# A change to a kernel

A Trainium2 kernel in raw Bass. Each change is traced through the code before it is run; then its result is given, and at the end why.

## The inputs

From the reference program:

~~~python
kernel_name = 'mk_gnn_resnorm_d4_gnn_r32_d0b686'
~~~

The reference program's inputs, by name, type and shape:

~~~text
x: float32 [3125, 256]
src: int32 [50000]
dst: int32 [50000]
edge_attr_3: float32 [50000, 3]
edge_weight: float32 [50000]
L0_gnn_weight: float32 [512, 256]
L0_gnn_bias: float32 [256]
L1_gnn_W: float32 [256, 256]
L1_gnn_a_src: float32 [8, 32]
L1_gnn_a_dst: float32 [8, 32]
L1_gnn_edge_W: float32 [256, 3]
L1_gnn_edge_b: float32 [256]
L1_gnn_bias: float32 [256]
L2_gnn_W_gcn: float32 [256, 64]
L2_gnn_b_gcn: float32 [64]
L2_gnn_g0: float32 [64]
L2_gnn_beta0: float32 [64]
L2_gnn_W1: float32 [64, 256]
L2_gnn_a_src1: float32 [4, 64]
L2_gnn_a_dst1: float32 [4, 64]
L2_gnn_b1: float32 [256]
L2_gnn_g1: float32 [256]
L2_gnn_beta1: float32 [256]
L2_gnn_W2: float32 [256, 256]
L2_gnn_a_src2: float32 [4, 64]
L2_gnn_a_dst2: float32 [4, 64]
L2_gnn_b2: float32 [256]
L2_gnn_g2: float32 [256]
L2_gnn_beta2: float32 [256]
L3_gnn_l0_w1: float32 [256, 256]
L3_gnn_l0_b1: float32 [256]
L3_gnn_l0_g1: float32 [256]
L3_gnn_l0_be1: float32 [256]
L3_gnn_l0_w2: float32 [256, 256]
L3_gnn_l0_b2: float32 [256]
L3_gnn_l0_g2: float32 [256]
L3_gnn_l0_be2: float32 [256]
L3_gnn_l1_w1: float32 [256, 256]
L3_gnn_l1_b1: float32 [256]
L3_gnn_l1_g1: float32 [256]
L3_gnn_l1_be1: float32 [256]
L3_gnn_l1_w2: float32 [256, 256]
L3_gnn_l1_b2: float32 [256]
L3_gnn_l1_g2: float32 [256]
L3_gnn_l1_be2: float32 [256]
L3_gnn_l2_w1: float32 [256, 256]
L3_gnn_l2_b1: float32 [256]
L3_gnn_l2_g1: float32 [256]
L3_gnn_l2_be1: float32 [256]
L3_gnn_l2_w2: float32 [256, 256]
L3_gnn_l2_b2: float32 [256]
~~~

## The kernel

This version passes the check below. Parts that the changes do not touch are left out, as marked.

~~~python
from contextlib import ExitStack
import concourse.bass as bass
from concourse import mybir
P = 128
N = 3125
NT = 25
NP = NT * P
E = 50000
ET = 392
EB, EQ = 4, 98
S = ET + NT - 1
SB, SQ = 4, 104
UN, HU = 16, 8
# ... lines 14 to 22 left out
HOLD, GRP = 8, 5
# ... lines 24 to 33 left out
GW = 272
# ... lines 35 to 38 left out
L0H = 4
QUADS = ET // L0H
FIRST = 12
WT = NT + 1
WCOLS = [2048, NP - 2048]
W_ZERO = 1280
QU = 4
# ... lines 46 to 55 left out
AX = mybir.AxisListType
# ... lines 57 to 61 left out
def build(nc, a):
    with ExitStack() as ctx:
# ... lines 64 to 69 left out
        shared_sb = sb("shared_sb", [P, 5 * HU * GW])
# ... lines 71 to 89 left out
        counts = sb("counts", [P, S], F16)
        carry_d = sb("carry_d", [EQ, NC])
        src_x = sb("src_x", [P, S], I32)
        src_xf, adj_xf, adj_f, w_xf, w_sum = [early_sb[:, j * S:(j + 1) * S] for j in range(5)]
# ... lines 94 to 96 left out
        lo_hot = sb("lo_hot", [P, UN // QU, P], BF16)
        not_lo = sb("not_lo", [P, QU, NT], BF16)
        lane_t = sb("lane_t", [P, 1])
        drel = sb("drel", [P, S])
# ... lines 101 to 104 left out
        with_first = sb("with_first", [SQ, SB, P])
        with_last = sb("with_last", [SQ, SB, P])
# ... lines 107 to 112 left out
        ident = sb("ident", [P, P])
        before = sb("before", [P, P])
        ones = sb("ones", [P, P])
# ... lines 116 to 137 left out
        apart = flat_p[:, 2176:2176 + 2 * QU * P].rearrange("p (h e) -> p h e", h=2)
# ... lines 139 to 141 left out
        flat_a = accum[:, :, :].rearrange("p t w -> p (t w)")
# ... lines 143 to 162 left out
        first_keys, last_keys = flat_o[0:8, 1024:1024 + S], flat_o[0:8, 1440:1440 + S]
# ... lines 164 to 169 left out
        neigh_t = flat_a[:, 0:NT * D].rearrange("p (t c n) -> p t c n", t=NT, c=DC)
        neigh_w = flat_a[:, 0:2 * NP].rearrange("p (c n) -> p c n", c=DC)
        w_ring = [resid_sb[:, 0:3 * WCOLS[0]].rearrange("p (r n) -> p r n", r=3),
                  score_sb[:, NT * GW:NT * GW + 3 * WCOLS[1]].rearrange("p (r n) -> p r n", r=3)]
# ... lines 174 to 181 stand in the diff
        def edge_rows(j):
            return flat_k[0:EQ, j * EB * P:(j + 1) * EB * P].rearrange("p (b e) -> p b e", b=EB)
        adj_d, adj_s, adj_c, adj_p, adj_n = [edge_rows(j).bitcast(I32) for j in range(5)]
        adj_row, adj_m, adj_t = edge_rows(5), edge_rows(6), edge_rows(7)
        prev_i = flat_k[0:EQ, 8 * EB * P:8 * EB * P + 1].bitcast(I32)
        prev_f = flat_k[0:EQ, 8 * EB * P + EB:8 * EB * P + EB + 1]
        carry_j = flat_k[0:EQ, 8 * EB * P + 2 * EB:8 * EB * P + 2 * EB + 1]
        carry_at = flat_k[0:EQ, 8 * EB * P + 3 * EB:8 * EB * P + 3 * EB + 1].bitcast(I32)
        weights_l1 = flat_k[:, 3456:3456 + 2 * GW].rearrange("p (c w) -> p c w", c=2)
# ... lines 191 to 199 stand in the diff
        ends_at = onehot[:, :, :].rearrange("p u w -> p (u w)").bitcast(BF16)[:, 0:2 * CW].rearrange("p (r w) -> p r w", r=2)
        peak_n = score_sb[:, NT * GW + S * 8:NT * GW + S * 8 + NT * 8].rearrange("p (t h) -> p t h", t=NT)
# ... lines 202 to 211 left out
        own_tmp = shared_sb[:, 0:GRP * D].rearrange("p (t h d) -> p t h d", t=GRP, h=4)
        sums_t = resid_sb[:, 0:2 * NP].rearrange("p (c n) -> p c n", c=2)
        crest_gcn = flat_pk[0:EQ, 2240:2240 + 64]
        h_gin = shared_sb[:, 0:NT * 3 * D // 2].bitcast(BF16).rearrange("p (t m d) -> p t m d", t=NT, m=3)
        c_gin = shared_sb[:, NT * 3 * D // 2:NT * 3 * D // 2 + 2 * EQ].rearrange("p (c w) -> p c w", c=2)
# ... lines 217 to 222 stand in the diff
        t_lo1 = dram("t_lo1", (S + UN, P), BF16)
        t_lo = dram("t_lo", ((S + UN) // QU, P, P), BF16)
# ... lines 225 to 243 left out
        w_ready = sem("w_ready")
        dv = sem("dv")
# ... lines 246 to 252 stand in the diff
            return [(n + end, c) for n, c in names]
        def by_layer(name, *counts):
            return [(f"{name}{k}", c) for k, c in enumerate(counts)]
        turns = [(n, NT) for n in ("x2", "gcnt", "gatt1", "gatt2", "l2r", "x3", "gint0", "gint1")]
        dense = ("gcn", "gin0", "gin1", "gin2")
        parts = [(f"{c}{n}", 1 if c else (5 if n == "gcn" else NT)) for n in dense for c in ("", "c")]
# ... lines 259 to 263 left out
        shared = [runs("_tp", *turns), runs("_ev", *turns), runs("_mm", *products), runs("_ev", *products),
# ... lines 265 to 268 left out
                  by_layer("segs_done", 4, 4, 4), by_layer("lrelu", 1, 1, 1), by_layer("alpha_sub", 2, 2, 2), by_layer("exp", 3, 2, 2),
                  by_layer("scores", 1, 1, 1), by_layer("ln", NG, NG, NC, NG), by_layer("gin_z", NC, NC, NC), by_layer("gin_h", NC, NC), by_layer("norm", NG, NG, NC, NG),
# ... lines 271 to 277 stand in the diff
                  [("ld_" + n, 16) for n in ("w0", "w1", "gcn")], [("ld_gat1", 80)], [("ld_gat2", 16)] + by_layer("ld_gin", 32, 32, 32),
# ... lines 279 to 285 left out
        def done(name):
            if name not in stage:
                stage[name] = (sem("s_" + name), 0)
            return stage[name][0]
        def count(name, n):
            return done(name), stage[name][1] + n
# ... lines 292 to 330 left out
        def _(sp):
            def put(dst, src, s, **how):
                sp.dma_start(dst, src, **how).then_inc(s, 16)
            put(te_last_i[:, :, :], a["dst2"].rearrange("(b q) e -> q b e", b=EB)[:, :, P - 1:P], done("ld_last"), allow_slow_non_contiguous=True)
            put(adj_d, a["dst2"].rearrange("(q b) e -> q b e", b=EB), done("ld_adj"))
# ... lines 336 to 341 stand in the diff
            put(t_key[0:ET, :].rearrange("(q b) e -> q b e", b=EB), adj_t, done("key_out"))
            put(t_key[ET:S, :], no_key, done("key_out"))
            sp.wait_ge(*count("keys", 1))
            put(t_drel.rearrange("(b q) e -> q b e", b=SB), drow_b, done("key_out"))
            sp.wait_ge(*count("keys", 2))
            put(t_hi.rearrange("(b q) e -> q b e", b=SB), hi_b, done("rows_out"))
            put(t_lo1[0:S, :].rearrange("(b q) e -> q b e", b=SB), lo_rows, done("rows_out"))
            put(t_lo1[S:S + UN, :], lo_rows[0:UN, 0, :], done("rows_out"))
            def on_each(t, first, n):
                return t[bass.ds(first, n), :].rearrange("s e -> (s e)").unsqueeze(0).to_broadcast([P, n * P])
# ... lines 352 to 362 stand in the diff
            for i in range(S // UN + 1):
# ... lines 364 to 368 left out
            for part in range(2):
                first = 0 if part == 0 else WCOLS[0]
                for t in range(WT):
# ... lines 372 to 374 left out
                    elif part == 0:
                        sp.wait_ge(*count("w_landed", QUADS))
                    if t >= 3:
                        sp.wait_ge(*count("w_used", part * NT + t - 2))
                    rows_t = P if t < NT else EQ
                    put(w_ring[part][0:rows_t, t % 3, :], w_rows[t * P:t * P + rows_t, first:first + WCOLS[part]], w_in[3 * part + t % 3])
            def score_rows(k):
# ... lines 382 to 385 left out
                def load_lo(i, h):
                    sp.wait_ge(*count("lo_hot", (2 * (S // UN) + 1) * k + 2 * i + h + 1))
                    sp.sem_inc(done("sp_go"), 1)
                    sp.dma_start(lo_w[:, h, :, :], t_lo[bass.ds(i * (UN // QU) + 2 * h, 2), :, :].rearrange("k p e -> p k e")).then_inc(lo_in[h], 16)
# ... lines 390 to 392 left out
                if k > 0:
                    def fetch_hot(i, q, first=False):
                        if not first:
                            sp.wait_ge(*count("dst_mm", S // QU * k + 8 * i + q - 5))
                        sp.sem_inc(done("sp_go"), 1)
                        sp.dma_start(hot_b[:, q, :, :].rearrange("p n e -> p (n e)"),
                                     t_hot[bass.ds(8 * i + q, 1), :, :].rearrange("a p e -> p (a e)")).then_inc(hot_in[q], 16)
# ... lines 400 to 410 left out
                def keep(i, q):
                    sp.wait_ge(*count("hot_k", 4 * i + q + 2))
                    sp.sem_inc(done("sp_go"), 1)
                    sp.dma_start(t_hot[bass.ds(4 * i + q, 1), :, :].rearrange("a p e -> p (a e)"),
                                 hot_k[:, q % 2, :, :].rearrange("p n e -> p (n e)")).then_inc(hot_kept[q % 2], 16)
                def fetch(i, q):
                    sp.wait_ge(*count("hot_s", 4 * i + q + 1))
                    sp.sem_inc(done("sp_go"), 1)
                    for j, t in enumerate((t_hi, t_drel)):
                        sp.dma_start(wide[:, q, j, :], on_each(t, i * UN + q * QU, QU)).then_inc(wide_in[q], 16)
                def fetch_attr(i, q):
                    sp.wait_ge(*count("attr_clear", 1))
                    sp.wait_ge(*count("enc_free", 4 * i + q + 1))
                    sp.sem_inc(done("sp_go"), 1)
# ... lines 425 to 469 left out
            sp.wait_ge(*count("diag_clear", 1))
# ... lines 471 to 493 left out
            for g in range(NG):
                first, last = GRP * g, min(GRP * g + GRP, whole)
# ... lines 496 to 500 left out
        def _(pool):
            pool.memset(prev_i, -1).then_inc(done("carry_set"), 1)
            pool.memset(flat_a[:, 6400:6400 + D], 0.0).then_inc(done("zeroed"), 1)
            pool.iota(iota[:, :], [[1, CW]], 0, 0, allow_small_or_imprecise_dtypes=True).then_inc(done("iota"), 1)
            pool.iota(iota_p[:, :], [[0, 1]], 0, 1, allow_small_or_imprecise_dtypes=True).then_inc(done("iota"), 1)
            pool.memset(ones[:, :], 1.0).then_inc(done("iota"), 1)
            pool.memset(flat_a[:, 5376:6400], 0.0).then_inc(done("zeroed"), 1)
            pool.wait_ge(*count("te", 1))
            for to, source, landing in ((key_i, a["dst2"], "key_rows"), (srow_i, a["src2"], "src_rows"), (attr_g, a["attr"], "attr_rows")):
                for b in range(SB):
                    pool.indirect_dma_start(to[:, b, :], None, source, bass.IndirectOffsetOnAxis(ap=te_i[:, b:b + 1], axis=0)).then_inc(done(landing), 16)
            pool.sem_inc(done("hot_s"), UN // QU)
            pool.wait_ge(*count("carry_at", 1))
            pool.indirect_dma_start(x_carry, None, a["x_pad"], bass.IndirectOffsetOnAxis(ap=carry_at, axis=0)).then_inc(done("x_carry"), 16)
# ... lines 515 to 521 stand in the diff
                                            None).then_inc((moved + gath)[n % (2 * NACC)], 16)
                    if n >= 2 * NACC and quads_by[n - 2 * NACC] > quads_by[n - 2 * NACC - 1]:
                        pool.sem_inc(done("w_landed"), quads_by[n - 2 * NACC] - quads_by[n - 2 * NACC - 1])
                for n in range(EDGES_T - 2 * NACC, EDGES_T):
                    pool.wait_ge(*written(0, n))
                pool.sem_inc(done("w_landed"), QUADS - quads_by[EDGES_T - 2 * NACC - 1])
            weight_sums()
            def adjacency():
                pool.wait_ge(*count("adj_zero", 16 * CLEAR * NG))
                pool.wait_ge(*count("counts", 1))
# ... lines 532 to 536 left out
            def carry_ends(name, ready):
                pool.wait_ge(*ready)
                for i, n in enumerate(SEQ):
                    if i >= 2:
                        pool.wait_ge(*count("agg_mm_" + name, i - 1))
                    pool.sem_inc(done("pool_go"), 1)
                    pool.tensor_scalar(ends_at[0:EQ, i % 2, :], iota[0:EQ, :], carry_d[:, n:n + 1], None, ALU.is_equal).then_inc(done("ends_" + name), 1)
            def gathers(g, tab, w, ready, n):
                def four(i, c, first=False):
# ... lines 546 to 549 left out
                    pool.sem_inc(done("pool_go"), 1)
# ... lines 551 to 554 left out
                def into(i, h, first=False):
                    pool.wait_ge(idx_ready, (S // HU) * g + (RS // HU) * i + h + 1)
                    pool.sem_inc(done("pool_go"), 1)
                    four(i, 2 * h, first)
                    four(i, 2 * h + 1, first)
                def looked_up():
                    for h in range(2):
                        pool.wait_ge(hot_kept[h], 16 * (S // QU // 2) + 16)
                    pool.wait_ge(*count("sc_dv", 2 + S // QU))
# ... lines 564 to 574 left out
            def gathers_x():
                pool.wait_ge(*count("table1", 16))
                pool.wait_ge(*count("kept", 32))
                for n in range(S // HU):
                    if n >= RG[1] // HU:
                        pool.wait_ge(msg_ready, S + HU * n - RG[1] + HU)
                    for c in (2 * n, 2 * n + 1):
                        if c >= 2:
                            pool.wait_ge(*landed(1, 0, c - 2))
                        pool.sem_inc(done("pool_go"), 1)
                        for u in range(c % 2 * GU, c % 2 * GU + GU):
                            pool.indirect_dma_start(x_rows[n % (RG[1] // HU)][:, u, :], None, table[1],
                                                    bass.IndirectOffsetOnAxis(ap=src_x[:, n * HU + u:n * HU + u + 1], axis=0)).then_inc(gath[c % NACC], 16)
# ... lines 588 to 590 left out
            pool.memset(early_sb[:, :].rearrange("p (u w) -> p u w", w=GW)[:, :, D + 8:D + 9], 1.0).then_inc(done("early_one"), 1)
# ... lines 592 to 595 left out
            for l in range(3):
                carry_ends(f"gin{l}", (step_mm, RS + 3 * S) if l == 0 else count(f"agg_mm_gin{l - 1}", NC))
# ... lines 598 to 603 stand in the diff
            tn_regs = [pe.alloc_register(f"pe_tn{u}") for u in range(UN)]
            def turn(name, f_in, src, bank, ready, tiles=range(NT)):
                for t in tiles:
# ... lines 607 to 613 left out
            pe.wait_ge(*count("step_mask", EB))
# ... lines 615 to 619 left out
            mm.then_inc(done("te_ps"), 1)
            for b in range(EB):
                mm = pe.matmul(ps[:, 0, 0:S], ones[0:EQ, :], mask_t[:, b, :], start=(b == 0), stop=(b == EB - 1))
            mm.then_inc(done("te_ps"), 1)
            for b in range(EB):
                mm = pe.matmul(ps[:, 3, 404:404 + NT], ones[0:EQ, :], tiles_le[:, b, :], start=(b == 0), stop=(b == EB - 1))
            mm.then_inc(done("te_ps"), 1)
            pe.wait_ge(*count("adj_rows", 1))
            for b in range(EB):
# ... lines 629 to 646 stand in the diff
                    if t == NT:
                        pe.wait_ge(*count("x_carry", 16))
                    for n, (bank, col, first, w) in enumerate(w_banks[part]):
                        if part == 1 and t == 0:
# ... lines 651 to 655 left out
                        rows_t = P if t < NT else EQ
                        lhs = hrows[:, t, f * P:(f + 1) * P] if t < NT else x_carry[:, f * P:(f + 1) * P]
                        mm = pe.matmul(ps[:, bank, col:col + w], lhs, w_ring[part][0:rows_t, t % 3, first:first + w], start=(t == 0 and col == 0), stop=(t == NT and (part, n) != (1, 2)))
                        if t == NT:
                            mm.then_inc(done("w_out"), 1)
# ... lines 661 to 666 stand in the diff
                n = product_at[kind, t]
                if n < 3:
# ... lines 669 to 999 left out
        def _(act):
            act.sem_inc(done("enc_done"), 2)
            act.sem_inc(done("hot_k"), 1)
            for h in range(2):
                act.sem_inc(hot_kept[h], 16)
            act.wait_ge(*count("zeroed", 2))
# ... lines 1006 to 1037 stand in the diff
            act.dma_start(weights[:, :, 0:D], a["L0_gnn_weight"].rearrange("(c p) n -> p c n", p=P)).then_inc(done("ld_w0"), 16)
            with act.Fori(FIRST // 2, FIRST // 2 + CLEAR * NG // 2) as i:
                for h in range(2):
                    act.dma_start(cells[bass.ds(2 * (i - FIRST // 2) + h, 1), :, :].rearrange("k p w -> p (k w)"), nothing).then_inc(done("adj_zero"), 16)
                    compare(i, h)
# ... lines 1043 to 1046 left out
            def turned(name, p, c, dst, bank=0, tiles=range(NT)):
                for t in tiles:
                    act.wait_ge(*count(name + "_tp", t + 1))
                    act.activation(dst[0:p, 0:c, t * P:(t + 1) * P], ps[0:p, bank + t % 4, 0:c * P].rearrange("p (c n) -> p c n", c=c),
                                   ACT.Copy).then_inc(done(name + "_ev"), 1)
# ... lines 1052 to 1055 left out
            def rows_out(name, w, scale=None, tiles=range(NT)):
                for t in tiles:
                    act.wait_ge(*count(name + "_mm", t + 1))
                    act.activation(hrows[:, t, 0:w], ps[:, 4 + t % 4, 0:w], ACT.Copy,
                                   scale=1.0 if scale is None else scale(t)).then_inc(done(name + "_ev"), 1)
            def encoded():
                with act.Fori(0, S // UN) as i:
                    for q in range(UN // QU):
# ... lines 1064 to 1068 left out
                        act.activation(apart[:, :, :], wide[:, q, :, :], ACT.Abs, bias=iota_m[:, :]).then_inc(done("apart"), 1)
                        act.wait_ge(*count("apart", n + 1))
                        act.wait_ge(hot_kept[q % 2], 8 * (4 * i + q - q % 2) + 16)
                        act.activation(hot_k[:, q % 2, :, :], apart[:, :, :], ACT.Relu, bias=ones[:, 0:1], scale=-1.0).then_inc(done("hot_k"), 1)
                        act.activation(hot_t[:, q % 2, :], apart[:, 1, :], ACT.Relu, bias=ones[:, 0:1], scale=-1.0).then_inc(done("hot_s"), 1)
                        act.wait_ge(*count("dst_used", 4 * i + q + 1))
                        act.wait_ge(*count("enc_free", 4 * i + q + 5))
                        act.activation(enc[:, q * QU:q * QU + QU, :], ps[:, 2:4, :].rearrange("p b (j d) -> p (b j) d", j=2),
                                       ACT.Relu).then_inc(done("enc_done"), 1)
            def index(g, i, h):
                at = place(g, i, h)
                act.activation(idx_a[:, at * HU:at * HU + HU], src_x[:, bass.ds(i * RS + h * HU, HU)], ACT.Copy).then_inc(idx_ready, 1)
            def first_indices(g):
                if g == 1:
                    act.sem_inc(idx_ready, S // HU)
# ... lines 1084 to 1088 left out
            def one_hot(g, i, h):
# ... lines 1090 to 1093 left out
                last.then_inc(done("gaps"), 1)
                act.wait_ge(*count("gaps", turn + 1))
                act.activation(onehot[:, pair, :], onehot[:, pair, :], ACT.Relu, bias=ones[:, 0:1], scale=-1.0).then_inc(oh_ready, 1)
            def edge_weights(g, i, h):
# ... lines 1098 to 1100 left out
                act.activation(around[g][place(g, i, h)][:, :, D:D + 8], alpha[:, now, :], ACT.Copy).then_inc(w_ready, 1)
# ... lines 1102 to 1161 left out
            def split(name, n, src, p0, rest, p1, ready, ahead=None):
                for t in range(n + 1):
                    if ahead is not None:
                        ahead(t)
                    if t < n:
                        act.wait_ge(*ready(t))
                        act.activation(p0(t), src(t), ACT.Copy).then_inc(done("p0_" + name), 1)
                    if t > 0:
                        act.wait_ge(*count("rest_" + name, t))
                        act.activation(p1(t - 1), rest(t - 1), ACT.Copy).then_inc(done("p1_" + name), 1)
            def first_layer_nodes():
# ... lines 1173 to 1181 left out
                def rows_of(g):
                    for t in range(GRP * g, GRP * g + GRP):
                        n = product_at["l1", t]
                        act.wait_ge(*count("node_mm", n + 1))
                        act.activation(hrows[:, t, 0:GW], ps[:, product_bank(n), 0:GW], ACT.Copy).then_inc(done("l1_ev"), 1)
# ... lines 1187 to 1193 stand in the diff
                    act.activation(neigh_w[:, 0, first:first + w], ps[:, bank, col:col + w], ACT.Copy).then_inc(done("w_ev_act"), 1)
                rooted(0)
# ... lines 1196 to 1199 left out
                for n in range(2):
                    bank, col, first, w = w_banks[1][n]
                    act.wait_ge(*count("w_out", 8 + n + 1))
                    act.activation(neigh_w[:, 0, WCOLS[0] + first:WCOLS[0] + first + w], ps[:, bank, col:col + w], ACT.Copy).then_inc(done("w_ev_act"), 1)
# ... lines 1204 to 1230 left out
            act.memzero(weights[:, 1, 0:D]).then_inc(done("diag_clear"), 1)
# ... lines 1232 to 1244 left out
            for g in range(NG):
                if g + 1 < NG:
                    rooted_five(g + 1)
                for t in tiles_of(g):
                    act.wait_ge(*count("x2_tp", t + 1))
                    act.activation(neigh_t[:, t, :, :], ps[:, t % 4, 0:D].rearrange("p (c n) -> p c n", c=DC), ACT.Copy).then_inc(done("x2_ev"), 1)
# ... lines 1251 to 1261 left out
            for j in range(NC + 1):
                if j < NC:
                    n0, w = NODE_CHUNKS[j]
                    act.activation(cols[0:64, 0, n0:n0 + w], cols[0:64, 0, n0:n0 + w], ACT.Identity, bias=bnsc[0:64, 0, 1:2],
                                   scale=bnsc[0:64, 0, 0:1]).then_inc(done("gat_in1"), 1)
# ... lines 1267 to 1326 left out
            def biased(name, dst, bias):
                n = 0
                for n0, w in NODE_CHUNKS:
                    for m in range(DC):
                        act.wait_ge(*count(name, n + 1))
                        act.activation(dst[:, m, n0:n0 + w], ps[:, 4 + n % 4, 0:w], ACT.Identity,
                                       bias=vec(bias, m)).then_inc(done(name + "_ev"), 1)
# ... lines 1334 to 1340 left out
            for l in range(3):
# ... lines 1342 to 1351 left out
                act.activation(c_gin[:, :, :], ps[:, 0:2, P:LAST_W], ACT.Copy).then_inc(done(f"carry_ev_gin{l}"), 1)
# ... lines 1353 to 1370 left out
        def _(dve):
            chain = [0]
            def link(ins):
                chain[0] += 1
# ... lines 1375 to 1381 stand in the diff
            dve.wait_ge(*count("iota", 3))
# ... lines 1383 to 1388 left out
            for b in range(EB):
                link(dve.tensor_scalar(te_last[:, b:b + 1], te_last[:, b:b + 1], iota_p[0:EQ, :], float(EQ * b + 1), ALU.add, ALU.add))
                dve.tensor_scalar(mask_t[:, b, :], iota[0:EQ, 0:S], te_last[:, b:b + 1], None, ALU.is_ge).then_inc(done("step_mask"), 1)
# ... lines 1392 to 1405 left out
            dve.wait_ge(*count("te_ps", 1))
            dve.tensor_copy(te_i[:, :], ps[0:SQ, 1, 0:SB]).then_inc(done("te"), 1)
# ... lines 1408 to 1410 left out
            dve.wait_ge(*count("te_ps", 2))
# ... lines 1412 to 1430 left out
            dve.scalar_tensor_tensor(adj_t, adj_n, float(P * AROW - CW), adj_row, ALU.mult, ALU.add).then_inc(done("adj_rows"), 1)
# ... lines 1432 to 1434 left out
            dve.wait_ge(*count("adj_tp", 1))
# ... lines 1436 to 1438 left out
            dve.tensor_scalar(need_i[:, :], need_f, float(QUADS), None, ALU.min).then_inc(done("need"), 1)
            by_quad = ps[:, 7, 0:ET].rearrange("p (b q) -> p q b", b=EB)
            dve.tensor_copy(w_x[:, 0:ET].rearrange("p (q b) -> p q b", b=EB), ps[:, 3, 0:ET].rearrange("p (b q) -> p q b", b=EB))
# ... lines 1442 to 1447 stand in the diff
            link(dve.tensor_copy(srow, srow_i))
            for b in range(SB):
                link(dve.tensor_scalar(drow[:, b, :], key[:, b, :], pre4[0:SQ, b:b + 1], None, ALU.add))
            dve.tensor_copy(drow_b, drow).then_inc(done("keys"), 1)
# ... lines 1452 to 1456 left out
            dve.tensor_copy(lo_rows, lo_rows_i).then_inc(done("keys"), 1)
            def barrier_of(out):
                link(dve.tensor_scalar(out, out, 1.0, BIG, ALU.subtract, ALU.mult))
            dve.wait_ge(*count("steps_ps", 1))
            dve.tensor_copy(src_xf[:, 0:S], ps[:, 2, 0:S]).then_inc(done("pre"), 1)
            dve.wait_ge(*count("pre", 1))
            def run_starts():
                link(dve.tensor_copy(src_x[:, :], src_xf[:, 0:S]))
                link(dve.memset(reset_f[:, :, 0:1], -BIG))
                link(dve.tensor_tensor(reset_f[:, :, 1:P], key[:, :, 1:P], key[:, :, 0:P - 1], ALU.is_equal))
                barrier_of(reset_f[:, :, 1:P])
            def run_ends():
                link(dve.memset(reset_r[:, :, P - 1:P], -BIG))
                link(dve.tensor_copy(reset_r[:, :, 0:P - 1], reset_f[:, :, 1:P]))
            def step_edge(same, at):
                for b in range(SB):
# ... lines 1473 to 1479 stand in the diff
            def through():
                link(dve.tensor_tensor(through_f[:, :], carry_ok[:, 0:S], last_keys, ALU.mult))
                link(dve.tensor_tensor(through_r[:, :], carry_ok[:, 1:S + 1], last_keys, ALU.mult))
                barrier_of(carry_ok[:, :])
                barrier_of(through_f[:, :])
                barrier_of(through_r[:, :])
            def weight_parts():
                dve.wait_ge(*count("ld_attrw", 16))
                link(dve.tensor_copy(attr_wb[:, :], attr_w[:, :]))
                link(dve.tensor_tensor(attr_w[:, :], attr_w[:, :], attr_wb[:, :], ALU.subtract))
                dve.tensor_copy(attr_wb[32:64, :], attr_w[32:64, :])
                link(dve.tensor_copy(attr_wb[64:AK, :], attr_w[64:AK, :]))
                link(dve.tensor_tensor(attr_w[64:AK, :], attr_w[64:AK, :], attr_wb[64:AK, :], ALU.subtract))
                link(dve.tensor_copy(attr_wb[64:AK, :], attr_w[64:AK, :]))
            def attr_part(m):
# ... lines 1495 to 1542 stand in the diff
                    last = dve.bn_stats(stats[:, t, 0:6], resid[:, t, :])
                link(last)
# ... lines 1545 to 1549 left out
            def centred(k, n, now):
# ... lines 1551 to 1553 left out
                dve.scalar_tensor_tensor(small[:, at, 3], mv[:, at, 0], -1.0, small[:, at, 2], ALU.mult, ALU.mult).then_inc(done(f"ln{k}"), 1)
# ... lines 1555 to 1570 left out
            def node_scores(k, H, name):
                dve.wait_ge(*count(name, NT))
                if H == 8:
# ... lines 1574 to 1579 left out
                    dve.tensor_tensor(src_b8[:, 2, :], src_r8, src_b8[:, 1, :], ALU.subtract).then_inc(done(f"scores{k}"), 1)
                else:
# ... lines 1582 to 1591 left out
                    dve.tensor_tensor(dst_b[:, :, 2, :], dst_r, dst_b[:, :, 1, :], ALU.subtract).then_inc(done(f"scores{k}"), 1)
            def edge_scores(k, H):
                def lo_compare(i, h):
                    dve.wait_ge(lo_in[h], 16 * ((S // UN + 1 - h) * k + i + 1))
                    dve.wait_ge(*count("src_mm", 4 * (S // UN) * k + 4 * i + 2 * h))
                    dve.tensor_scalar(lo_hot[:, 2 * h:2 * h + 2, :], lo_w[:, h, :, :], lane_t[:, :], None, ALU.is_equal).then_inc(done("lo_hot"), 1)
                def of_nodes(i, q):
# ... lines 1599 to 1601 left out
                    dve.tensor_reduce(alpha[:, now, 0:4], ps[:, q % 2, 0:QU * NT * H].rearrange("p (u h t) -> p u h t", u=QU, h=H),
                                      AX.X, ALU.max).then_inc(done("src_used"), 1)
# ... lines 1604 to 1608 left out
                    dve.tensor_tensor(alpha[:, now, 0:4], alpha[:, now, 0:4], peak[:, now, 0:4], ALU.add).then_inc(done("sc_dv"), 1)
                def of_edges(i, q):
# ... lines 1611 to 1621 left out
                    last = dve.tensor_tensor(by_head[:, :, :, 0:32], enc[:, q * QU:q * QU + QU, :].rearrange("p u (h d) -> p u h d", h=8),
# ... lines 1623 to 1626 left out
                    dve.tensor_reduce(alpha[:, now, :], by_head, AX.X, ALU.add).then_inc(done("sc_dv"), 1)
# ... lines 1628 to 1790 left out
            def first_layer_nodes():
                def evicted(n, part):
                    bank, col, first, w = w_banks[part][n]
# ... lines 1794 to 1968 left out
def kernel(**inputs):
# ... lines 1970 to 1974 left out
    def tiles(x, fill, n):
# ... lines 1976 to 1981 left out
    arrays["ew2"] = tiles(v["edge_weight"], 0, ET)
# ... lines 1983 to 2010 left out
~~~

## The check

Each version is built for the chip and then run in the instruction-level simulator with its race detector on. The run must end, and the outputs must be finite and agree with the reference within bounds. A version can fail by a data race, a semaphore race, a deadlock, NaN or inf, wrong values, a read of memory that it has not written, or a refusal by the build. The simulator fills memory that was never written with NaN and refuses most reads of bytes that still belong to an earlier tile.

## Change 1, to the kernel above

~~~diff
--- before.py
+++ after.py
@@ -174,8 +174,9 @@
         w_banks = [[(4 * f + v, 0, v * 512, 512) for f in range(DC) for v in range(4)],
                    [at for f in range(DC) for at in ((2 * f, 0, 0, 512), (2 * f + 1, 0, 512, 512), (4, f * P, 1024, P))]]
         x_carry = shared_sb[0:EQ, 1024:1024 + D]
-        wide_w = shared_sb[:, 0:2 * L0H * P].rearrange("p (h e) -> p h e", h=2)
-        w_eq = flat_a[:, 2048:4096].rearrange("p (u e) -> p u e", u=L0H)
+        ew_q = shared_sb[0:EQ, 0:EB * P].rearrange("p (b e) -> p b e", b=EB)
+        values = flat_a[:, 2048:2832].bitcast(BF16).rearrange("p (j v) -> p j v", v=4)
+        same_key = [buf.bitcast(BF16).rearrange("p (u e) -> p u e", u=L0H) for buf in (shared_sb[:, 3200:4224], flat_a[:, 2880:3904])]
         tiles_le = flat_a[0:EQ, 4096:4096 + EB * NT].rearrange("p (b t) -> p b t", b=EB)
         flat_k = score_sb[:, NT * GW:NT * GW + 2 * S * 8]
         attr_b = flat_k[0:SQ, 0:SB * 6 * P].bitcast(BF16).rearrange("p (b m e) -> p b m e", b=SB, m=3)
@@ -191,9 +192,7 @@
         no_key = flat_k[0:S - ET, 9 * EB * P:9 * EB * P + P]
         lo_rows = flat_k[0:SQ, 5216:5472].bitcast(BF16).rearrange("p (b e) -> p b e", b=SB)
         lo_rows_i = flat_k[0:SQ, 5472:5984].rearrange("p (b e) -> p b e", b=SB).bitcast(I32)
-        counted_f = flat_k[:, 4800:4800 + S]
         wide_key = shared_sb[:, 2176:2176 + 2 * L0H * P].rearrange("p (h e) -> p h e", h=2)
-        key_eq = shared_sb[:, 3200:3200 + L0H * L0H * P // 2].bitcast(BF16).rearrange("p (u e) -> p u e", u=L0H)
         key_gap = flat_a[:, 4224:4224 + 2 * L0H * P].rearrange("p (u e) -> p u e", u=2)
         ring = {"gcn": shared_sb[:, 0:HOLD * GRP * CW // 2].bitcast(F16).rearrange("p (r c w) -> p r c w", r=HOLD, c=GRP),
                 "gin": score_sb[:, 0:HOLD * GRP * CW // 2].bitcast(F16).rearrange("p (r c w) -> p r c w", r=HOLD, c=GRP)}
@@ -217,6 +216,10 @@
         cb_gin = score_sb[0:EQ, 10240:10240 + 3 * D // 2].bitcast(BF16).rearrange("p (m d) -> p m d", m=3)
         rest_gin = score_sb[:, 11776:11776 + 4 * D].rearrange("p (r d) -> p r d", r=4)
         ps = ctx.enter_context(nc.psum_tensor("ps", [P, 8, 512], F32))
+        ps_flat = ps[:, :, :].rearrange("p b c -> p (b c)")
+        BANK_Q = 512 // (4 * L0H)
+        SUMS_AT = 4 * 512
+        sums_of = lambda n: (min(BANK_Q * n, QUADS), min(BANK_Q * n + BANK_Q, QUADS))
         table = [dram(f"table{k}", (NP, DX if k == 1 else D)) for k in range(3)]
         t_adj = dram("t_adj", (ACELLS, 1), F16)
         t_key = dram("t_key", (S, P))
@@ -246,7 +249,7 @@
         moved = [sem(f"moved{k}") for k in range(NACC)]
         attr_in = [sem(f"attr_in{h}") for h in range(2)]
         key_in = [sem(f"key_in{h}") for h in range(2)]
-        in_four, so_far = attr_in + key_in, [0, 0, 16 * QUADS, 16 * QUADS]
+        in_four, so_far = attr_in + key_in, [0, 0, 16 * (QUADS // 2), 16 * (QUADS // 2)]
         adj_in = [sem(f"adj_in{r}") for r in range(HOLD)]
         adj_used = sem("adj_used")
         def runs(end, *names):
@@ -271,7 +274,7 @@
                   [(f"elu_neg{k}", NC) for k in (1, 2)], [(f"elu_exp{k}", NC) for k in (1, 2)], [(f"elu_x{k}", NC) for k in (1, 2)],
                   [(f"elu_bias{k}", 1) for k in (1, 2)],
                   [(f"{n}{k}", c) for k in (1, 2) for n, c in (("gat_in", NC), ("self_sub", 1), ("gat_out", NG))] + [("elu2", NC)],
-                  [("weighted1", 2), ("self_w1", 1), ("weighted2", 2), ("self_w2", 1)], [("diag_clear", 1), ("apart", S // QU), ("gaps", 3 * (S // HU))], [("x1_back", 16), ("x2_back", 16)], [("step_mask", EB), ("te", 1), ("adj_rows", 1), ("adj_ev", 1), ("keys", 2), ("pre", 1), ("attr_split", 1)], [("te_ps", 3), ("adj_tp", 1), ("steps_ps", 2), ("steps_ev", 3), ("early_one", 1)],
+                  [("weighted1", 2), ("self_w1", 1), ("weighted2", 2), ("self_w2", 1)], [("diag_clear", 1), ("apart", S // QU), ("gaps", 3 * (S // HU))], [("x1_back", 16), ("x2_back", 16)], [("step_mask", EB), ("te", 1), ("adj_rows", 1), ("adj_ev", 1), ("keys", 2), ("pre", 1), ("attr_split", 1)], [("te_ps", 3), ("adj_tp", 1), ("steps_ps", 2), ("steps_ev", 1), ("early_one", 1)],
                   [("p0_" + n, c) for n, c in parts], [("rest_" + n, c) for n, c in parts],
                   [("p1_" + n, c) for n, c in parts], [("split_" + n, c) for n, c in parts],
                   [("carry_ev_" + n, 1) for n in dense], [("carry_tp_" + n, 1) for n in dense[1:]],
@@ -336,6 +339,7 @@
             put(adj_s, a["src2"].rearrange("(q b) e -> q b e", b=EB), done("ld_adj"))
             sp.wait_ge(*count("carry_set", 1))
             put(prev_i[1:EQ, :], a["dst2"].rearrange("(q b) e -> q b e", b=EB)[0:EQ - 1, EB - 1, P - 1:P], done("ld_adj"), allow_slow_non_contiguous=True)
+            put(ew_q, a["ew2"].rearrange("(q b) e -> q b e", b=EB), done("ld_ew"))
             put(attr_w[:, :], a["attr_w"], done("ld_attrw"))
             put(hrows[:, :, 0:D], a["x_pad"].rearrange("(t p) d -> p t d", p=P), done("ld_xh"))
             sp.wait_ge(*count("adj_rows", 1))
@@ -352,11 +356,10 @@
             sp.wait_ge(*count("key_out", 48))
             with sp.Fori(0, QUADS // 2) as i:
                 for h in range(2):
-                    sp.wait_ge(*count("counted", 2 * i + h + 1))
+                    sp.wait_ge(*count("same_dve", 2 * i + h + 1))
                     sp.wait_ge(*count("key_used", 2 * i + h + 1))
                     sp.sem_inc(done("sp_go"), 1)
                     sp.dma_start(wide_key[:, h, :], on_each(t_key, i * 2 * L0H + h * L0H, L0H)).then_inc(key_in[h], 16)
-                    sp.dma_start(wide_w[:, h, :], on_each(a["ew2"], i * 2 * L0H + h * L0H, L0H)).then_inc(key_in[h], 16)
             put(weights_l1[:, :, 0:D], a["L1_gnn_W"].rearrange("(c p) n -> p c n", p=P), done("ld_w1"))
             sp.wait_ge(*count("rows_out", 48))
             by_steps = t_lo.rearrange("n (j r) e -> (n j) r e", j=QU)
@@ -515,7 +518,7 @@
             def weight_sums():
                 pool.wait_ge(*count("w_zero", 16 * (WT // 2)))
                 for n, j in enumerate(w_order):
-                    pool.wait_ge(*count("counted", j // L0H + 3))
+                    pool.wait_ge(*count("w_summed", j // L0H // BANK_Q + 1))
                     if n >= 2 * NACC:
                         pool.wait_ge(*written(0, n - 2 * NACC))
                     pool.indirect_dma_start(t_w, bass.IndirectOffsetOnAxis(ap=w_x[:, j:j + 1], axis=0), w_sum[:, j:j + 1],
@@ -598,6 +601,7 @@
         @block.tensor
         def _(pe):
             pe.sem_inc(step_mm, RS)
+            pe.sem_inc(done("quad_sum"), 2)
             pe.sem_inc(done("enc_free"), 4)
             pe.sem_inc(done("src_mm"), 2)
             pe.sem_inc(done("dst_mm"), 2)
@@ -629,18 +633,23 @@
                 pe.transpose(ps[:, 3, b * EQ:(b + 1) * EQ], adj_m[:, b, :], ident[0:EQ, 0:EQ])
                 mm = pe.transpose(ps[:, 7, b * EQ:(b + 1) * EQ], adj_t[:, b, :], ident[0:EQ, 0:EQ])
             mm.then_inc(done("adj_tp"), 1)
+            pe.wait_ge(*count("ld_ew", 16))
+            for b in range(EB):
+                mm = pe.transpose(ps[:, 6, b * EQ:(b + 1) * EQ], ew_q[:, b, :], ident[0:EQ, 0:EQ])
+            mm.then_inc(done("ew_tp"), 1)
             pe.wait_ge(*count("keys", 1))
             for n, t in ((2, srow), (4, drow)):
                 for b in range(SB):
                     mm = pe.transpose(ps[:, n, b * SQ:(b + 1) * SQ], t[:, b, :], ident[0:SQ, 0:SQ])
             mm.then_inc(done("steps_ps"), 1)
             pe.wait_ge(*count("keys", 2))
+            pe.wait_ge(*count("values", 1))
             for n in range(2):
                 for b in range(SB):
                     mm = pe.matmul(ps[0:8, 5 + n, b * SQ:(b + 1) * SQ], edge_keys[:, n, b, :], ident[0:SQ, 0:SQ], start=True, stop=True)
             mm.then_inc(done("steps_ps"), 1)
             pe.wait_ge(*count("pre", 1))
-            pe.wait_ge(*count("steps_ev", 3))
+            pe.wait_ge(*count("steps_ev", 1))
             def weighted_rows(part, between=lambda t: None):
                 for t in range(WT):
                     pe.wait_ge(w_in[3 * part + t % 3], 16 * (t // 3 + 1))
@@ -661,6 +670,19 @@
                     if t < NT:
                         mm.then_inc(done("w_used"), 1)
                     between(t)
+            pe.wait_ge(*count("adj_ev", 1))
+            with pe.Fori(0, QUADS // 2) as i:
+                for h in range(2):
+                    k = 2 * i + h
+                    pe.wait_ge(*count("same_dve", k + 3))
+                    pe.wait_ge(*count("same_act", k + 1))
+                    for u in range(L0H):
+                        out = ps_flat[:, bass.ds(SUMS_AT + 4 * L0H * k + 4 * u, 4)]
+                        for b in range(L0H):
+                            mm = pe.matmul(out, same_key[h][:, b, u * P:(u + 1) * P], values[:, bass.ds(L0H * k + b, 1), :].rearrange("p j v -> p (j v)"),
+                                           start=(b == 0), stop=(b == L0H - 1))
+                    mm.then_inc(done("quad_sum"), 1)
+            pe.wait_ge(*count("w_summed", 4))
             pe.wait_ge(*count("ld_xh", 16))
             weighted_rows(0)
             def product(kind, t, parts):
@@ -1006,32 +1028,19 @@
             no_sums = flat_a[:, 5376:5376 + W_ZERO].unsqueeze(1).to_broadcast([P, 2 * NP // W_ZERO, W_ZERO])
             for part in t_w.rearrange("(k p n w) o -> k p n (w o)", k=WT // 2, p=P, w=W_ZERO):
                 act.dma_start(part, no_sums).then_inc(done("w_zero"), 16)
-            act.wait_ge(*count("steps_ps", 2))
-            act.activation(drel[:, :], ps[:, 4, 0:S], ACT.Copy).then_inc(done("steps_ev"), 1)
-            act.activation(first_keys, ps[0:8, 5, 0:S], ACT.Copy).then_inc(done("steps_ev"), 1)
-            act.activation(last_keys, ps[0:8, 6, 0:S], ACT.Copy).then_inc(done("steps_ev"), 1)
             def compare(i, h):
                 k = 2 * i + h
-                act.wait_ge(key_in[h], 32 * i + 32)
-                act.wait_ge(*count("key_eq", k + 1))
-                at = [bass.ds(i * 2 * L0H + h * L0H + 2 + u, 1) for u in range(2)]
-                for u in range(2):
-                    last = act.activation(key_gap[:, u, :], wide_key[:, h, :], ACT.Abs, bias=adj_f[:, at[u]], scale=-1.0)
-                last.then_inc(done("key_used"), 1)
+                act.wait_ge(key_in[h], 16 * i + 16)
+                act.activation(key_gap[:, h, :], wide_key[:, h, :], ACT.Abs, bias=adj_f[:, bass.ds(k * L0H + L0H - 1, 1)], scale=-1.0).then_inc(done("key_used"), 1)
                 act.wait_ge(*count("key_used", k + 3))
-                for u in range(2):
-                    last = act.activation(key_eq[:, 2 + u, :], key_gap[:, u, :], ACT.Relu, bias=ones[:, 0:1], scale=-1.0, accum_out=counted_f[:, at[u]])
-                last.then_inc(done("key_eq"), 1)
-            act.sem_inc(done("key_eq"), 1)
-            act.sem_inc(done("key_used"), 2)
+                act.wait_ge(*count("quad_sum", k + 1))
+                act.activation(same_key[h][:, L0H - 1, :], key_gap[:, h, :], ACT.Relu, bias=ones[:, 0:1], scale=-1.0).then_inc(done("same_act"), 1)
+            act.sem_inc(done("key_used"), FIRST + 2)
+            act.sem_inc(done("same_act"), FIRST)
             nothing = flat_a[0:P // 2, 5376:5376 + GRP * CW // 2].bitcast(F16)
             cells = t_adj.rearrange("(k p w) o -> k p (w o)", k=CLEAR * NG, p=P // 2)
+            act.wait_ge(*count("attr_split", 1))
             act.wait_ge(*count("adj_ev", 1))
-            with act.Fori(0, FIRST // 2) as i:
-                for h in range(2):
-                    compare(i, h)
-            act.wait_ge(*count("attr_split", 1))
-            act.wait_ge(*count("steps_ev", 3))
             act.dma_start(t_attr.rearrange("(b q) e -> q b e", b=SB), attr_b.rearrange("p b m e -> p b (m e)")).then_inc(done("attr_out"), 16)
             act.dma_start(rows[:, :, :], a["rows"]).then_inc(done("ld_rows"), 16)
             act.dma_start(vecs[:, :, :], a["vecs"]).then_inc(done("ld_vecs"), 16)
@@ -1187,7 +1196,6 @@
                 normal = lambda g: normalise(0, g + 1, range(GRP * g, GRP * g + GRP))
                 act.wait_ge(*count("key_out", 48))
                 act.wait_ge(*count("rows_out", 48))
-                act.wait_ge(*count("counted", QUADS + 2))
                 for n in range(4):
                     bank, col, first, w = w_banks[0][n]
                     act.wait_ge(*count("w_out", n + 1))
@@ -1375,7 +1383,7 @@
                 ins.then_inc(dv, 1)
                 dve.wait_ge(dv, chain[0])
             dve.sem_inc(step_acc, len(RING))
-            for name, n in (("src_used", 2), ("dst_used", 2), ("counted", 2), ("lo_hot", 2), ("sc_dv", 2)):
+            for name, n in (("src_used", 2), ("dst_used", 2), ("same_dve", 2), ("lo_hot", 2), ("sc_dv", 2)):
                 dve.sem_inc(done(name), n)
             tn_regs = [dve.alloc_register(f"tn{u}") for u in range(HU)]
             pre4 = flat_a[:, 4200:4204]
@@ -1442,6 +1450,16 @@
             dve.tensor_copy(adj_x[:, 0:ET], ps[:, 7, 0:ET])
             dve.tensor_copy(adj_f[:, 0:ET].rearrange("p (q b) -> p q b", b=EB), by_quad).then_inc(done("adj_ev"), 1)
             dve.wait_ge(*count("adj_ev", 1))
+            ew_t = ps[:, 6, 0:ET].rearrange("p (b q) -> p q b", b=EB)
+            rest = w_sum[:, 0:ET].rearrange("p (q b) -> p q b", b=EB)
+            parts = [values[:, :, v].rearrange("p (q b) -> p q b", b=EB) for v in range(4)]
+            dve.memset(values[:, :, 0:1], 1.0)
+            dve.wait_ge(*count("ew_tp", 1))
+            link(dve.tensor_copy(parts[1], ew_t))
+            link(dve.tensor_tensor(rest, ew_t, parts[1], ALU.subtract))
+            link(dve.tensor_copy(parts[2], rest))
+            dve.tensor_tensor(parts[3], rest, parts[2], ALU.subtract).then_inc(done("values"), 1)
+            dve.wait_ge(*count("values", 1))
             dve.wait_ge(*count("key_rows", 16 * SB))
             dve.wait_ge(*count("src_rows", 16 * SB))
             link(dve.tensor_copy(key, key_i))
@@ -1473,7 +1491,11 @@
                     link(dve.tensor_scalar(same[:, b, :], key[:, b, :], key[:, b, at], None, ALU.is_equal))
                 barrier_of(same[:, :, :])
             def carries():
-                dve.wait_ge(*count("steps_ev", 3))
+                dve.wait_ge(*count("steps_ps", 2))
+                dve.tensor_copy(drel[:, :], ps[:, 4, 0:S])
+                dve.tensor_copy(first_keys, ps[0:8, 5, 0:S])
+                dve.tensor_copy(last_keys, ps[0:8, 6, 0:S]).then_inc(done("steps_ev"), 1)
+                dve.wait_ge(*count("steps_ev", 1))
                 link(dve.memset(carry_ok[:, :], 0.0))
                 link(dve.tensor_tensor(carry_ok[:, 1:S], first_keys[:, 1:S], last_keys[:, 0:S - 1], ALU.is_equal))
                 link(dve.tensor_tensor(last_keys, first_keys, last_keys, ALU.is_equal))
@@ -1495,48 +1517,36 @@
                 link(dve.tensor_copy(attr_b[:, :, m, :], attr_g))
             def attr_rest(m):
                 link(dve.tensor_tensor(attr_g, attr_g, attr_b[:, :, m, :], ALU.subtract))
-            def compare(i, h):
+            def compare(i, h, tiles=L0H - 1):
                 k = 2 * i + h
-                dve.wait_ge(key_in[h], 32 * i + 32)
-                dve.wait_ge(*count("counted", k + 2))
-                for u in range(L0H):
-                    at = bass.ds(k * L0H + u, 1)
-                    dve.scalar_tensor_tensor(w_eq[:, u, :], wide_key[:, h, :], adj_f[:, at], wide_w[:, h, :], ALU.is_equal, ALU.mult, accum_out=w_sum[:, at])
-                for u in range(2):
-                    at = bass.ds(k * L0H + u, 1)
-                    last = dve.tensor_scalar(key_eq[:, u, :], wide_key[:, h, :], adj_f[:, at], 0.0, ALU.is_equal, ALU.add, accum_out=counted_f[:, at])
-                last.then_inc(done("counted"), 1)
-            compare(0, 0)
-            compare(0, 1)
-            run_starts()
-            compare(1, 0)
-            run_ends()
-            step_edge(with_first, slice(0, 1))
-            compare(1, 1)
-            step_edge(with_last, slice(P - 1, P))
-            compare(2, 0)
-            carries()
-            compare(2, 1)
-            through()
-            compare(3, 0)
-            weight_parts()
-            dve.wait_ge(*count("attr_rows", 16 * SB))
-            compare(3, 1)
-            attr_part(0)
-            compare(4, 0)
-            attr_rest(0)
-            compare(4, 1)
-            attr_part(1)
-            compare(5, 0)
-            attr_rest(1)
-            compare(5, 1)
+                dve.wait_ge(key_in[h], 16 * i + 16)
+                dve.wait_ge(*count("quad_sum", k + 1))
+                for u in range(tiles):
+                    last = dve.tensor_scalar(same_key[h][:, u, :], wide_key[:, h, :], adj_f[:, bass.ds(k * L0H + u, 1)], None, ALU.is_equal)
+                last.then_inc(done("same_dve"), 1)
+            def bank_of_sums(n):
+                first, last = sums_of(n)
+                dve.wait_ge(*count("quad_sum", last + 2))
+                out = ps_flat[:, SUMS_AT + 4 * L0H * first:SUMS_AT + 4 * L0H * last].rearrange("p (j v) -> p j v", v=4)
+                dve.tensor_reduce(w_sum[:, L0H * first:L0H * last], out[:, :, 1:4], AX.X, ALU.add)
+                dve.tensor_copy(counts[:, 0:ET].rearrange("p (b q) -> p q b", b=EB)[:, first:last, :],
+                                out[:, :, 0].rearrange("p (q b) -> p q b", b=EB)).then_inc(done("w_summed"), 1)
+            for k, work in enumerate(((carries,), (through,), (run_starts,), (run_ends,), (lambda: step_edge(with_first, slice(0, 1)),), (lambda: step_edge(with_last, slice(P - 1, P)),),
+                                      (weight_parts,), (lambda: attr_part(0),), (lambda: attr_rest(0),), (lambda: attr_part(1),), (lambda: attr_rest(1),), ())):
+                compare(k // 2, k % 2, L0H)
+                if k == 7:
+                    dve.wait_ge(*count("attr_rows", 16 * SB))
+                for part in work:
+                    part()
             dve.tensor_copy(attr_b[:, :, 2, :], attr_g).then_inc(done("attr_split"), 1)
-            with dve.Fori(FIRST // 2, QUADS // 2) as i:
-                for h in range(2):
-                    compare(i, h)
-            dve.wait_ge(*count("counted", QUADS + 2))
-            dve.wait_ge(*count("key_eq", QUADS + 1))
-            dve.tensor_copy(counts[:, 0:ET].rearrange("p (b q) -> p b q", b=EB), counted_f[:, 0:ET].rearrange("p (q b) -> p b q", b=EB)).then_inc(done("counts"), 1)
+            for n, (first, last) in enumerate(((FIRST // 2, BANK_Q // 2 + 1), (BANK_Q // 2 + 1, BANK_Q + 1), (BANK_Q + 1, QUADS // 2))):
+                with dve.Fori(first, last) as i:
+                    for h in range(2):
+                        compare(i, h)
+                bank_of_sums(n)
+            bank_of_sums(3)
+            dve.wait_ge(*count("w_summed", 4))
+            dve.sem_inc(done("counts"), 1)
             all_rows = lambda v, w=D: v.unsqueeze(1).to_broadcast([P, NT, w])
             def spread(k, now):
                 for t in now:
~~~

### Trace

1. Hunks in order.
 - Views: `wide_w`, `w_eq`, `counted_f`, `key_eq` go. `ew_q` (shared_sb 0:512), `values` (flat_a 2048:2832) and two `same_key` buffers (shared_sb 3200:4224, flat_a 2880:3904) come.
 - `ps_flat`, `BANK_Q`=32, `SUMS_AT`=2048 (bank 4), `sums_of`.
 - `so_far` for key_in halves; `steps_ev` shrinks from 3 to 1.
 - SP: `ld_ew` added; the key loop waits on `same_dve` and loses its weight DMA.
 - Pool: waits on `w_summed`.
 - PE: `quad_sum` preload, edge-weight transpose into bank 6, wait on `values`, loop of summing matmuls into banks 4 to 7, wait on `w_summed`.
 - ACT: evictions removed, compare reduced to one tile, first loop removed, `counted` wait removed.
 - DVE: `values` built, `carries` evicts three PSUM rows, new compare, `bank_of_sums`, reordered side work.

2. Shapes. QUADS=98. `values` is 784 fp32 = 1568 bf16 = 392×4, ending at 2832, below 2880. Each `same_key` is 1024 fp32 = 2048 bf16 = 4×512, as the old `key_eq` was. `same_key[1]` ends at 3904, below `tiles_le` (4096), `pre4` (4200) and `key_gap` (4224:5248). `same_key[0]` starts where `wide_key` (2176:3200) ends. `x_carry` 1024:1280 clears `ew_q`.

3. Arithmetic. For quad k, `same_key[h][e, b, u*P+e']` is 1 when the key of edge e in tile b equals the key of e' in tile u. As lhsT with `values[e, 4k+b, :]` it gives for e' the count and three weight parts, summed over b. Those are the old totals over the quad. The weight split is bf16, rest bf16, rest bf16, so products with 0/1 accumulate in fp32 with error far below bf16. `ew_q` uses "(q b)", and transposes at b*EQ read back as "(b q) -> q b" give j=4q+b, the index of `adj_f`. Does the counts layout match? `counts` "(b q) -> q b" sliced first:last takes `out` "(q b)": equal.

4. PSUM groups. Each u opens with start at b=0 and closes at b=3 before the next u. A start clears bits, not data, in the bank, and the earlier u is finished. Sixteen columns per quad, 32 quads per bank: no output crosses a bank. Quads 96 and 97 use columns 0:32 of bank 7. All columns that `bank_of_sums` reads are written.

5. Semaphores at the first trips. Preloads: same_dve 2, quad_sum 2, key_used 14, same_act 12. SP k=0 needs same_dve 1 and key_used 1. DVE k=0 needs key_in[0] 16 and quad_sum 1, then same_dve=3. `carries` needs steps_ps 2, which PE reaches after `keys` and `values`, both earlier on DVE. DVE k=1 needs quad_sum 2, held. k=2 needs quad_sum 3, so PE k=0: that wants steps_ev 1 (from `carries`, already run), same_dve 3 and same_act 1. No cycle.

6. Trip k=12: SP needs same_dve 13 (DVE k=10 done) and key_used 13. ACT gets there after `attr_split`, which DVE raises after its twelve full compares; these need no ACT work thanks to the preloads, issued before ACT's wait. Abs brings key_used to 15 = k+3. Relu waits quad_sum 13 = PE k=10 done, so buffer 0 is free. same_act becomes 13 = k+1. SP k=14 needs key_used 15 and same_dve 15. Last trip k=97: PE needs same_dve 100 = 2+98 and same_act 98 = 12+86. All balance.

7. Is `key_gap[:, h]` overwritten at k+2 before Relu k has read it? No wait on ACT names that Relu's own increment. The read precedes the write on ACT, which the Trainium skill's tensor-engine page calls strict FIFO, and the further compare between them waits `key_used` k+4, raised by its Abs behind that Relu, so that wait covers the read. `encoded` also rewrites `apart` behind two Relus on ACT, after waiting for their increments of `hot_k` and `hot_s`. Read after write is covered by key_used k+3. This closes as ordered.

8. Bank conflicts. DVE loops end at k=33, 65, 97. `bank_of_sums(0)` waits quad_sum 34: PE has done k=31, may work on 32 and 33 in bank 5, while DVE reads bank 4. Next wait 66, PE in bank 6, read in 5. Next 98, PE in bank 7, read in 6. Last wait 100, PE done. Then PE waits w_summed 4 before `weighted_rows` writes all banks.

9. Earlier users of banks 4 to 7. Bank 6 holds `ew_t`; the edge_keys matmul into it waits on `values`, raised after both reads. Banks 4, 5, 6 are evicted before steps_ev. Bank 7 (`by_quad`) is read before adj_ev, which PE waits for. Each DVE op has one PSUM input, and the PE writes fp32.

10. Shared semaphore group: te_ps 3, adj_tp 1, steps_ps 2, steps_ev 1, early_one 1. The DVE increment follows its wait for steps_ps 2; early_one follows on Pool after weight_sums, hence after w_summed. The total matches. key_in totals: 49 DMAs each, 16×49 = 784 = the new `so_far`. New names outside the groups get their own semaphores through `done`; the total number cannot be formed.

11. Removed waits. ACT's `counted` wait guarded flat_a before `neigh_w`; now w_out comes after every summing matmul and w_summed, which covers same_key and values. ACT's `steps_ev` wait is replaced by attr_split, later on DVE than `carries`. The old `counts` wait on key_eq is replaced by w_summed 4. Pool's `j // L0H // BANK_Q + 1` gives the bank holding j, and the reduce precedes the incrementing copy on DVE.

12. Reordering: `carries` and `through` now run before `run_starts`. Their printed inputs are PSUM banks 4, 5 and 6, first_keys, last_keys and carry_ok; run_starts reads src_xf and key. Both result sets were live together before, so they do not depend on each other.

13. Early lifetimes. `ew_q` is filled soon after carry_set, and `values` before the key rows are converted, both earlier than `wide_w` and `w_eq` were. `adj_f` and the other early views were live beside those buffers, so they are elsewhere. Places of mask_t, key_i, srow_i and drow_b stand in left-out lines; no printed line puts them at shared_sb 0:512 or flat_a 2048:2832. `rest` borrows w_sum, rewritten only after values is raised.

14. ACT's remaining compares stand in left-out lines 1043 to 1046; the old key_eq total of QUADS+1 required them to cover every quad.

15. Dynamic `bass.ds` on the PE output and moving operand: partition dim untouched, 4 columns, 16-byte aligned. Register use on PE cannot be totalled.

16. Weighing: no printed line yields a fault. The riskiest new access is the DVE read of a sums bank beside PE writes, closed by `dve.wait_ge(*count("quad_sum", last + 2))` with PE already past that bank. Residual risk is the early placement of `ew_q` and `values`. The forecast is a pass.

Verdict before the run: it passes the check (chance of passing: 73 in 100).

### Result

The version passed the check. It also gave the right result on a Trainium2 chip.

## Why change 1 passed

A near version deadlocked:

~~~text
DeadlockException: Deadlock detected!
simulate(): machine quiescent with 15 timeline(s) still parked — deadlock:
  Core 0: DVE waits for PE, PE waits for PL, PL waits for DVE.
  The program has branches, so an instruction said to be still to come may never run.
  Core 0: DVE is stuck at I-24207 (TensorScalarPtr, kernel.py:1525): s_quad_sum (Sem236) is 0 and must be >= 1. PE I-8568 (EventSemaphore,
~~~

From that version to this one:

~~~diff
--- before.py
+++ after.py
@@ -602,4 +602,5 @@
         def _(pe):
             pe.sem_inc(step_mm, RS)
+            pe.sem_inc(done("quad_sum"), 2)
             pe.sem_inc(done("enc_free"), 4)
             pe.sem_inc(done("src_mm"), 2)
@@ -670,5 +671,4 @@
                         mm.then_inc(done("w_used"), 1)
                     between(t)
-            pe.sem_inc(done("quad_sum"), 2)
             pe.wait_ge(*count("adj_ev", 1))
             with pe.Fori(0, QUADS // 2) as i:
~~~

The tight place is DVE's first compare. It waits on `quad_sum` at `k + 1`, which is 1, and `carries`, whose last copy raises `steps_ev`, runs only after it. PE holds at `pe.wait_ge(*count("steps_ev", 1))` before its summing loop. The first compare must therefore be let through by something that is not behind that wait, here by something PE does before it. `pe.sem_inc(done("quad_sum"), 2)`, among PE's first instructions, does it: compares 0 and 1 need 1 and 2. Compare 2 needs 3, which PE's quad 0 supplies after `carries` has run.

The near version put that increment below the definition of `weighted_rows`, hence behind the `steps_ev` wait. Its message fits: DVE stuck with `s_quad_sum` at 0 and needing 1. PE's own stuck wait is cut off; likely it is `steps_ev`. The message routes PE through Pool. That is likely because `steps_ev` shares a list, and so a semaphore, with `early_one`, which Pool raises only after `weight_sums`, itself waiting on DVE's `w_summed`. The rule comes from the code: credit that admits a first trip must precede any wait which that trip's engine has yet to satisfy.

The trace in hindsight. The forecast was right. Step 5 decided it: it counts the preload of 2 and follows DVE through `carries` to PE's quad 0. It does not say that the preload stands ahead of the `steps_ev` wait, a fact on which its "No cycle" depends. One detail is false, without effect on the verdict: step 15 calls both dynamic operands 16-byte aligned, but only the PSUM output moves in 16-byte steps. The moving operand takes four bf16 per tile, so it starts at multiples of 8 bytes, which is still a whole number of elements. Step 12's last inference is also weak: result sets that were live together share no bytes, which does not by itself show that neither reads the other. The recounted values hold: 100 and 98 at quad 97, bank waits 34, 66, 98 and 100, and 784 per half of `key_in`. Step 11's order of reduce before copy rests on DVE issue order alone. Steps 12, 13 and 14 rest partly on left-out lines, as do the semaphore total in step 10 and the register count in step 15. The pass in the simulator and the right result on the chip settle those doubts for this version.

To carry over. When a new loop's first trips run on preloaded semaphore credit, check where the preload stands in its engine's stream. It must come before every wait that the credited engine satisfies only after its first trip.
